# A change to a kernel

A Trainium2 kernel in raw Bass. Each change is traced through the code before it is run; then its result is given, and at the end why.

## The inputs

The reference program's inputs, by name, type and shape:

~~~text
L0_attn_hidden_states: float32 [8, 512, 128]
L0_attn_Wq: float32 [128, 128]
L0_attn_bq: float32 [128]
L0_attn_Wk: float32 [128, 128]
L0_attn_bk: float32 [128]
L0_attn_Wv: float32 [128, 128]
L0_attn_bv: float32 [128]
L0_attn_Wo: float32 [128, 128]
L0_attn_bo: float32 [128]
L0_attn_lambda_q1: float32 [16]
L0_attn_lambda_k1: float32 [16]
L0_attn_lambda_q2: float32 [16]
L0_attn_lambda_k2: float32 [16]
L0_attn_ln_w: float32 [128]
L0_attn_ln_b: float32 [128]
L0_ffn_W1: float32 [8, 128, 512]
L0_ffn_b1: float32 [8, 512]
L0_ffn_W2: float32 [8, 512, 128]
L0_ffn_b2: float32 [8, 128]
~~~

## The kernel

This version passes the check below. Parts that the changes do not touch are left out, as marked.

~~~python
import concourse.bass as bass
from concourse import mybir
from contextlib import ExitStack
F32 = mybir.dt.float32
BF16 = mybir.dt.bfloat16
I32 = mybir.dt.int32
ALU = mybir.AluOpType
ACT = mybir.ActivationFunctionType
AX = mybir.AxisListType
P = 128
B, S, D = 8, 512, 128
HEADS, HD = 8, 16
HALF = HEADS // 2
C = S // P
NT = B * C
EXP = 8
FF = 4 * D
FC = FF // P
FT = NT + (EXP * (P - 1)) // P
LAM_INIT = 0.8
OUT_SCALE = 1.0 - LAM_INIT
EPS = 1e-5
SCALE = 1.0 / HD ** 0.5
PARTS = 3
Q_PART = [0, 1, 2, 0, 1, 0]
K_PART = [0, 0, 0, 1, 1, 2]
MAX_ROW = len(Q_PART) * HD
KROWS = MAX_ROW + PARTS
VW = 32
STK = 3
PR = 8
T_B2, T_W1, T_B1 = 0, D, D + FF
TW = D + FF + FC
LAG = 24
FFN_FIRST = 26.0
FFN_PACE = 5.0
H1, D0, D1 = 1.01, 3.3, 3.85
TT = 1.1
STATS_AT = (-31, -30.9, -30.5, -28.5, -27.5, -25.1, -25.0, -24.9)
SHIFT_AT = (-30.7, -30.3, -28.6, -27.4, -25.05, -24.95, -24.85, -24.8)
NORM_AT = (-30, -29.8, -28.4, -26.2, -24.9, -24.7, -24.75, -24.6)
POOL_NORM = (6, 7)
QKV_AT = (-27, 4, 40, 72, 104, 136, 168, 200)
GATHER_PACE = 3.9
EXP_OFF, PV_OFF = 0.2, 3.5
Z_SLACK = 4
FOLD_AT = 20
GATE_STEPS = 4
POOL_FINISH = (5, 6)
DVE_FINISH = tuple(b for b in range(B) if b not in POOL_FINISH)
FINISH_AT = (8.1, 8.2, 12.1, 12.2, 14.5, 8.1, 8.2, 18)
ROUTE_AT = (-22, -21, -20)
ROWS_AT = (-19, -18.9, -18.8, -18.7)
INVERT_AT = -18
EXPERTS_AT = tuple(-22.5 + 0.05 * e for e in range(EXP))
ROW_GROUPS = 4
RING = 3
WB = 3
XS = 3
def schedule():
    steps = []
    def at(time, *step):
        steps.append((time, len(steps), step))
    for b in range(B):
        at(STATS_AT[b], "stats", b)
        at(SHIFT_AT[b], "shift", b)
        at(NORM_AT[b], "norm", b)
        at(NORM_AT[b] + 0.01, "store_xn", b)
        qkv = QKV_AT[b]
        at(qkv, "transpose_x", b)
        at(qkv + 3 if b else -26, "project", b, 0)
        at(qkv + 7 if b else -25.9, "project", b, 1)
        at(qkv + 5 if b else -25.6, "split", b, 0)
        at(qkv + 9 if b else -25.5, "split", b, 1)
        at(32 * b + LAG - 27.8 if b else FOLD_AT + 0.2, "values", b)
        for j in range(4):
            at(qkv + (9.5, 11, 14, 15.5)[j] if b else -23 + 0.1 * j, "stack", b, j)
        for n in range(32 * b, 32 * b + 32):
            at(n, "score", n)
            at(n + LAG + EXP_OFF, "exp", n)
            if n % 4 == 3:
                at(n + LAG + PV_OFF, "pv", n // 4)
        for grp in (2 * b, 2 * b + 1):
# ... lines 84 to 86 left out
            at(16 * grp + LAG + 22.2, "turn_o", grp)
        at(32 * b + LAG + 39.5, "norm_o", b)
        slack = Z_SLACK if b < B - 1 else 0
        at(32 * b + LAG + 43.8 + slack, "scale_o", b)
        at(32 * b + LAG + 46.3 + slack, "turn_z", b)
        at(32 * b + LAG + 49.3 + slack, "project_o", b)
    at(-29.7, "fold_qk")
    for e in range(EXP):
        at(EXPERTS_AT[e], "load_expert", e)
    at(EXPERTS_AT[-1] + 0.01, "ones")
    at(FOLD_AT, "fold")
    at(FOLD_AT + 0.1, "bias_o")
    at(FOLD_AT + 0.5, "b1")
    at(FOLD_AT + 0.6, "table")
    for i in range(3):
        at(ROUTE_AT[i], "route", i)
    at(ROWS_AT[0] - 0.1, "tokens")
    for q in range(ROW_GROUPS):
        at(ROWS_AT[q], "rows", q)
    at(INVERT_AT, "invert")
    t = FFN_FIRST
    for f in range(FT):
        at(t - 6, "load_tile", f)
# ... lines 110 to 119 left out
    last = 32 * B + LAG
# ... lines 121 to 124 left out
def gated_attention_moe(nc, x, wq, bq, wk, bk, wv, bv, wo, bo, lq1, lk1, lq2, lk2,
                        ln_w, ln_b, w1, b1, w2, b2, out):
    steps = schedule()
    uses, fills = {}, {}
# ... lines 129 to 138 left out
    xn_rows = nc.dram_tensor("xn_rows", (NT * P, D), F32, kind="Internal").ap()
    sorted_y = nc.dram_tensor("sorted_y", (FT * P, D), F32, kind="Internal").ap()
    ctx = ExitStack()
    with ctx:
        def sb(name, shape, dt=F32):
            return ctx.enter_context(nc.sbuf_tensor(name, shape, dt))
        def bank(name):
            return ctx.enter_context(nc.psum_tensor(name, [P, 512], F32))
        def sem(name):
            return ctx.enter_context(nc.semaphore(name))
        ident = sb("ident", [P, P])
        before = sb("before", [P, P])
        ones = sb("ones", [P, P])
        iota_bf = sb("iota_bf", [P, P], BF16)
        row_of = sb("row_of", [P, 1])
        iota = sb("iota", [P, 40])
        neg_half = sb("neg_half", [P, C])
        wq_sb = sb("wq_sb", [P, D])
        wk_sb = sb("wk_sb", [P, D])
        wv_sb = sb("wv_sb", [P, D])
        wo_sb = sb("wo_sb", [P, D])
        wqk = sb("wqk", [P, 2, D])
        qk_bias = sb("qk_bias", [P, 2])
# ... lines 162 to 175 left out
        table = sb("table", [P, (EXP + 1) * TW])
# ... lines 177 to 179 left out
        stats = sb("stats", [P, C, 6])
        mv = sb("mv", [P, NT, 2])
        var_eps = sb("var_eps", [P, NT])
        rstd = sb("rstd", [P, NT])
        shift = sb("shift", [P, NT])
        xT = sb("xT", [P, 2, S])
        parts = sb("parts", [P, 2, PARTS, S], BF16)
        rest = sb("rest", [P, 2, S])
# ... lines 188 to 194 left out
        ident_bf = sb("ident_bf", [P, P], BF16)
# ... lines 196 to 203 left out
        var_eps_o = sb("var_eps_o", [P, C])
        rstd_o = sb("rstd_o", [P, C])
# ... lines 206 to 220 left out
        base = sb("base", [P, EXP])
        slot_f = sb("slot_f", [P, NT])
        slot = sb("slot", [P, NT], I32)
        texp_f = sb("texp_f", [P, FT])
        texp = sb("texp", [P, FT], I32)
        inverse = sb("inverse", [P, FT], I32)
        xs = sb("xs", [P, XS, D])
        xsT = sb("xsT", [P, 2, P])
        pair = sb("pair", [P, WB, 2 * TW])
        x_again = table[:, 0:NT * D].rearrange("p (t d) -> p t d", d=D)
        hT = sb("hT", [P, 2, 2 * FC, P])
        work = hT[:, :, :, :].rearrange("p a k n -> p (a k n)")
        cmp = work[:, 0:512]
# ... lines 234 to 238 left out
        slot_tile_i = work[:, 1936:1936 + NT].bitcast(I32)
        slot_row = work[:, 1968:1968 + NT]
        slot_tile = work[:, 2000:2000 + NT]
# ... lines 242 to 244 left out
        at_row = flat_pair[:, 0:NT * P // 2].bitcast(BF16).rearrange("p (t r) -> p t r", r=P)
        token = (flat_pair[:, NT * P // 2:NT * P // 2 + NT * FT].bitcast(BF16)
                 .rearrange("p (t k f) -> p t k f", k=2, f=FT))
# ... lines 248 to 252 left out
        consts_ready = sem("consts_ready")
# ... lines 254 to 257 left out
        shift_ready = sem("shift_ready")
# ... lines 259 to 263 left out
        qk_loaded = sem("qk_loaded")
        qk_folded = sem("qk_folded")
# ... lines 266 to 269 left out
        stats_ready = sem("stats_ready")
        rstd_ready = sem("rstd_ready")
        xn_ready = [sem(f"xn_ready{b}") for b in range(B)]
        shared_filled = sem("shared_filled")
        counts_read = sem("counts_read")
        xT_ready = sem("xT_ready")
        high_ready = sem("high_ready")
        rest_ready = sem("rest_ready")
        mid_ready = sem("mid_ready")
        low_ready = sem("low_ready")
# ... lines 280 to 296 left out
        z_ready = sem("z_ready")
        zT_ready = sem("zT_ready")
        s_ready = sem("s_ready")
        xn_stored = sem("xn_stored")
        slots_ready = sem("slots_ready")
        at_row_ready = sem("at_row_ready")
        token_ready = sem("token_ready")
        inverse_ready = sem("inverse_ready")
        count_ready = sem("count_ready")
        seen_ready = sem("seen_ready")
        texp_ready = sem("texp_ready")
        tile_loaded = [sem(f"tile_loaded{i}") for i in range(XS)]
        pair_loaded = [sem(f"pair_loaded{i}") for i in range(WB)]
        xsT_ready = sem("xsT_ready")
# ... lines 311 to 321 left out
        block = ctx.enter_context(nc.Block())
        def row(ap):
            return ap.rearrange("(a n) -> a n", a=1)
        SMALL = 6
        def finish(eng, ops, b, link):
            eng.wait_ge(gate_ready, b * GATE_STEPS // B + 1)
            eng.wait_ge(x_reloaded[b], 16)
            eng.wait_ge(s_ready, b + 1)
            tok = slice(C * b, C * b + C)
            link(ops.tensor_tensor(s_sb[:, tok, :], s_sb[:, tok, :], yg[:, tok, :], ALU.mult))
            return ops.tensor_tensor(s_sb[:, tok, :], s_sb[:, tok, :], x_again[:, tok, :], ALU.add)
        @block.sync
        def _(sp):
            def load_x(b):
                sp.dma_start(xin[:, C * b:C * b + C, :], x_v[b]).then_inc(x_loaded[b], 16)
            for b in range(B):
                load_x(b)
            sp.dma_start(wv_sb[:, :], wv).then_inc(small_loaded, 16)
# ... lines 340 to 345 left out
            w2_tab = w2_sb[:, :].rearrange("p (e c n) -> p e c n", c=FC, n=D)
            def stack(queue, b, j):
                i, half = divmod(j, 2)
                dst, order = ((qs, Q_PART), (ks, K_PART))[i]
                for blk in range(3 * half, 3 * half + 3):
                    queue.dma_start(dst[blk * HD:(blk + 1) * HD, b % STK, :, :],
                                    parts[:, i, order[blk], :]).then_inc(stacked[b % STK], 16)
            for s in steps:
                kind = s[0]
                if kind == "stack":
                    b, j = s[1:]
                    sp.wait_ge(low_ready, 2 * b + j // 2 + 1)
                    if b >= STK:
                        sp.wait_ge(exp_done, 32 * (b - STK + 1))
# ... lines 360 to 399 left out
                elif kind == "reload_x":
                    for i in range(WB):
                        sp.wait_ge(pair_loaded[i], 16 * len(range(i, FT, WB)))
                    for b in range(B):
                        sp.dma_start(x_again[:, C * b:C * b + C, :], x_v[b]).then_inc(x_reloaded[b], 16)
                elif kind == "finish":
                    b = s[1]
                    if b in POOL_FINISH:
                        sp.wait_ge(pool_out_ready, POOL_FINISH.index(b) + 1)
                    else:
                        sp.wait_ge(out_ready, DVE_FINISH.index(b) + 1)
                    sp.dma_start(out_v[b], s_sb[:, C * b:C * b + C, :]).then_inc(out_stored, 16)
            sp.wait_ge(out_stored, 16 * B)
        @block.gpsimd
        def _(pool):
            chain = [0]
            def link(ins):
                chain[0] += 1
                ins.then_inc(pool_chain, 1)
                pool.wait_ge(pool_chain, chain[0])
            g = nc.gpsimd
            link(g.memset(ident[:, :], 0.0))
            link(g.affine_select(out=ident[:, :], in_=ident[:, :], compare_op=ALU.not_equal, fill=1.0,
                                 base=0, pattern=[[-1, P]], channel_multiplier=1))
            link(g.memset(ones[:, :], 1.0))
            link(g.affine_select(out=before[:, :], in_=ones[:, :], compare_op=ALU.is_gt, fill=0.0,
                                 base=0, pattern=[[1, P]], channel_multiplier=-1))
            g.memset(neg_half[:, :], -0.5).then_inc(consts_ready, 1)
            link(g.iota(iota_i, pattern=[[1, P]], base=0, channel_multiplier=0))
            g.tensor_copy(iota_bf[:, :], iota_i)
            g.tensor_copy(iota[:, :], iota_i[:, 0:40])
            link(g.iota(row_of_i, pattern=[[0, 1]], base=0, channel_multiplier=NT))
            g.tensor_copy(row_of[:, :], row_of_i).then_inc(iota_ready, 1)
            for s in steps:
                kind = s[0]
                if kind == "stats":
                    b = s[1]
                    tok = slice(C * b, C * b + C)
                    pool.wait_ge(stats_ready, b + 1)
                    link(g.tensor_scalar(var_eps[:, tok], mv[:, tok, 1], EPS, None, ALU.add))
                    g.tensor_tensor(rstd[:, tok], var_eps[:, tok], neg_half[:, :], ALU.pow).then_inc(rstd_ready, 1)
                elif kind == "norm" and s[1] in POOL_NORM:
                    b = s[1]
                    pool.wait_ge(shift_ready, b + 1)
                    for t in range(C * b, C * b + C):
                        last = g.tensor_scalar(xn[:, t, :], xin[:, t, :], rstd[:, t:t + 1], shift[:, t:t + 1],
                                               ALU.mult, ALU.add)
                    last.then_inc(xn_ready[b], 1)
                elif kind == "table":
                    pool.wait_ge(expert_loaded, 16 * 3 * (EXP + 1))
                    tab = table[:, :].rearrange("p (e w) -> p e w", e=EXP + 1)
                    g.tensor_tensor(tab[:, 0:EXP, T_B2:T_B2 + D], tab[:, 0:EXP, T_B2:T_B2 + D],
                                    tab[:, 1:EXP + 1, T_B2:T_B2 + D], ALU.add).then_inc(table_ready, 1)
                elif kind == "load_tile":
                    f = s[1]
                    if f == 0:
                        pool.wait_ge(inverse_ready, 1)
                        pool.wait_ge(xn_stored, 16 * B)
                    if f >= XS:
                        pool.wait_ge(xsT_ready, f - XS + 1)
                    pool.indirect_dma_start(
                        xs[:, f % XS, :], None, xn_rows,
                        bass.IndirectOffsetOnAxis(ap=inverse[:, f:f + 1], axis=0)).then_inc(tile_loaded[f % XS], 16)
                elif kind == "split" and s[1] >= 2:
                    b, i = s[1:]
                    n = 2 * b + i
                    pool.wait_ge(rest_ready, n + 1)
                    if b >= 1:
                        pool.wait_ge(stacked[(b - 1) % STK], 12 * 16 * ((b - 1) // STK + 1))
                    g.tensor_copy(parts[:, i, 1, :], rest[:, i, :]).then_inc(mid_ready, 1)
                    pool.wait_ge(mid_ready, n + 1)
                    g.tensor_tensor(parts[:, i, 2, :], rest[:, i, :], parts[:, i, 1, :],
                                    ALU.subtract).then_inc(low_ready, 1)
                elif kind == "norm_o":
                    b = s[1]
                    pool.wait_ge(stats_o_ready, b + 1)
                    if b >= 1:
                        pool.wait_ge(z_ready, b)
                    link(g.tensor_scalar(var_eps_o[:, :], mv_o[:, :, 1], EPS, None, ALU.add))
                    link(g.tensor_tensor(rstd_o[:, :], var_eps_o[:, :], neg_half[:, :], ALU.pow))
                    link(g.tensor_scalar(shift_o[:, :], mv_o[:, :, 0], -1.0, None, ALU.mult))
                    g.tensor_tensor(shift_o[:, :], shift_o[:, :], rstd_o[:, :], ALU.mult).then_inc(rstd_o_ready, 1)
                elif kind == "finish" and s[1] in POOL_FINISH:
                    finish(pool, g, s[1], link).then_inc(pool_out_ready, 1)
                elif kind == "gather":
                    if s[1] == 0:
                        for i in range(2):
                            pool.wait_ge(y_stored[i], 16 * len(range(i, FT, 2)))
                        pool.wait_ge(slots_ready, 1)
                    for t in range(C * s[1], C * s[1] + C):
                        pool.indirect_dma_start(
# ... lines 491 to 493 left out
        def _(act):
            a = nc.scalar
            act.dma_start(wq_sb[:, :], wq).then_inc(qk_loaded, 16)
            act.dma_start(wk_sb[:, :], wk).then_inc(qk_loaded, 16)
            for i, vec in enumerate((bq, bk)):
                act.dma_start(qk_bias[:, i:i + 1], vec.rearrange("(h d) -> d h", d=HD),
                              allow_slow_non_contiguous=True).then_inc(qk_loaded, 16)
            act.dma_start(lams[:, 0, :], row(lq1).to_broadcast([P, HD])).then_inc(lam_dots, 16)
            act.dma_start(lams[:, 1, :], row(lq2).to_broadcast([P, HD])).then_inc(lam_dots, 16)
            act.dma_start(lams[:, 2, :], row(lk1).to_broadcast([P, HD])).then_inc(lam_dots, 16)
            act.dma_start(lams[:, 3, :], row(lk2).to_broadcast([P, HD])).then_inc(lam_dots, 16)
            act.dma_start(b1_rows[:, :], b1.rearrange("e (c p) -> (e c) p", p=P)).then_inc(b1_loaded, 16)
            for s in steps:
                kind = s[0]
                shared = ring[uses[s] % RING] if s in uses else None
                if kind == "norm" and s[1] not in POOL_NORM:
                    b = s[1]
                    act.wait_ge(shift_ready, b + 1)
                    for t in range(C * b, C * b + C):
                        last = a.activation(xn[:, t, :], xin[:, t, :], ACT.Identity,
                                            bias=shift[:, t:t + 1], scale=rstd[:, t:t + 1])
                    last.then_inc(xn_ready[b], 1)
                elif kind == "fold":
                    act.wait_ge(lam_dots, 65)
                    a.activation(lam_exp[:, :], lam_dot[:, :], ACT.Exp).then_inc(lam_exps, 1)
                elif kind == "project":
                    b, i = s[1:]
                    act.wait_ge(shared_filled, fills[s])
                    if b == 0:
                        act.wait_ge(qk_loaded, 16 * 4)
                    if b >= 1:
                        act.wait_ge(stacked[(b - 1) % STK], 12 * 16 * ((b - 1) // STK + 1))
                    a.activation(parts[:, i, 0, :], shared[:, :], ACT.Identity,
                                 bias=qk_bias[:, i:i + 1]).then_inc(high_ready, 1)
                elif kind == "split" and s[1] < 2:
                    b, i = s[1:]
                    act.wait_ge(rest_ready, 2 * b + i + 1)
                    a.activation(parts[:, i, 1, :], rest[:, i, :], ACT.Copy).then_inc(mid_ready, 1)
                elif kind == "exp":
                    n = s[1]
                    act.wait_ge(exp_filled, n + 1)
                    if n >= PR:
                        act.wait_ge(pv_done, (n - PR) // 4 + 1)
                    a.activation(probs[:, n % PR, :], exp_bank[n % 2][:, :], ACT.Exp,
                                 scale=SCALE).then_inc(exp_done, 1)
# ... lines 539 to 565 left out
        def _(dve):
            v = nc.vector
            chain = [0]
            def link(ins):
                chain[0] += 1
                ins.then_inc(dve_chain, 1)
                dve.wait_ge(dve_chain, chain[0])
# ... lines 573 to 576 left out
            def fold():
                dve.wait_ge(lam_dots, 64)
                link(v.tensor_tensor(lam_prod[:, :, :], lams[:, 0:2, :], lams[:, 2:4, :], ALU.mult))
                v.tensor_reduce(lam_dot[:, :], lam_prod[:, :, :], AX.X, ALU.add).then_inc(lam_dots, 1)
                dve.wait_ge(lam_exps, 1)
                link(v.tensor_tensor(neg_lam[:, :], lam_exp[:, 1:2], lam_exp[:, 0:1], ALU.subtract))
                link(v.tensor_scalar(neg_lam[:, :], neg_lam[:, :], -LAM_INIT, None, ALU.add))
                dve.wait_ge(small_loaded, 16 * SMALL)
                w = HALF * HD
                v.scalar_tensor_tensor(wv_eff[:, :], wv_sb[:, w:2 * w], neg_lam[:, 0:1], wv_sb[:, 0:w],
                                       ALU.mult, ALU.add)
                v.scalar_tensor_tensor(bv_eff[:, :], bv_sb[:, w:2 * w], neg_lam[:, 0:1], bv_sb[:, 0:w],
                                       ALU.mult, ALU.add)
                link(v.tensor_scalar(wo_eff[:, :], wo_sb[:, :], lnw_sb[:, 0:1], OUT_SCALE, ALU.mult, ALU.mult))
                v.tensor_scalar(lnb_wide[:, :], ones[:, :], lnb_sb[:, 0:1], OUT_SCALE,
                                ALU.mult, ALU.mult).then_inc(folded, 1)
            def count_groups():
                dve.wait_ge(iota_ready, 1)
                two = cmp[:, 0:2 * NT].rearrange("p (t k) -> p t k", k=2)
                link(v.tensor_tensor(two, xin[:, :, 0:2], rstd[:, :].unsqueeze(2).to_broadcast([P, NT, 2]), ALU.mult))
                link(v.tensor_tensor(two, two, shift[:, :].unsqueeze(2).to_broadcast([P, NT, 2]), ALU.add))
                link(v.tensor_tensor(v01[:, :], two[:, :, 0], two[:, :, 1], ALU.add))
                link(v.scalar_tensor_tensor(v_abs[:, :], v01[:, :], -1.0, v01[:, :], ALU.mult, ALU.max))
                c3 = cmp[:, 0:NT * 15].rearrange("p (t k) -> p t k", k=15)
                link(v.tensor_tensor(c3, v_abs[:, :].unsqueeze(2).to_broadcast([P, NT, 15]),
                                     iota[:, 1:16].unsqueeze(1).to_broadcast([P, NT, 15]), ALU.is_ge))
                link(v.tensor_reduce(n_abs[:, :], c3, AX.X, ALU.add))
                link(v.tensor_scalar(sign[:, :], v01[:, :], 0.0, 2.0, ALU.is_ge, ALU.mult))
                link(v.scalar_tensor_tensor(h[:, :], sign[:, :], -1.0, n_abs[:, :], ALU.add, ALU.mult))
                v.tensor_scalar(wrap[:, 0, :], h[:, :], 0.0, 8.0, ALU.is_lt, ALU.mult)
                v.tensor_scalar(wrap[:, 1, :], h[:, :], -8.0, 8.0, ALU.is_lt, ALU.mult)
                link(v.tensor_scalar(wrap[:, 2, :], h[:, :], 8.0, -8.0, ALU.is_ge, ALU.mult))
                for i in range(3):
                    link(v.tensor_tensor(h[:, :], h[:, :], wrap[:, i, :], ALU.add))
                link(v.tensor_tensor(onehot[:, :, :], h[:, :].unsqueeze(1).to_broadcast([P, EXP, NT]),
                                     iota[:, 0:EXP].unsqueeze(2).to_broadcast([P, EXP, NT]), ALU.is_equal))
                v.tensor_reduce(count[:, :], onehot[:, :, :], AX.X, ALU.add).then_inc(count_ready, 1)
                flat = work[:, 768:1024]
                link(v.tensor_tensor_scan(flat, work[:, 512:768], zeros,
                                          0.0, ALU.add, ALU.add))
                v.tensor_tensor(seen[:, :, :], seen[:, :, :], onehot[:, :, :], ALU.subtract).then_inc(seen_ready, 1)
            def make_slots(fill, shared):
                dve.wait_ge(shared_filled, fill)
# ... lines 620 to 626 left out
                v.scalar_tensor_tensor(base[:, :], tile_base[:, :], float(P), shared[:, 0:EXP],
                                       ALU.mult, ALU.add).then_inc(counts_read, 1)
                dve.wait_ge(counts_read, 1)
                dve.wait_ge(seen_ready, 1)
# ... lines 631 to 634 left out
                link(v.tensor_reduce(slot_f[:, :], seen[:, :, :].rearrange("p e t -> p t e"), AX.X, ALU.add))
                v.tensor_copy(slot[:, :], slot_f[:, :]).then_inc(slots_ready, 1)
                dve.wait_ge(slots_ready, 1)
                v.tensor_scalar(slot_row_i, slot[:, :], P - 1, None, ALU.bitwise_and)
                link(v.tensor_scalar(slot_tile_i, slot[:, :], 7, None, ALU.logical_shift_right))
                v.tensor_copy(slot_row, slot_row_i)
                link(v.tensor_copy(slot_tile, slot_tile_i))
            def find_tokens():
                link(v.tensor_tensor(in_tile, slot_tile.unsqueeze(2).to_broadcast([P, NT, FT]),
                                     iota[:, 0:FT].unsqueeze(1).to_broadcast([P, NT, FT]), ALU.is_equal))
                v.tensor_tensor(token[:, :, 0, :], in_tile,
                                iota[:, 0:NT].unsqueeze(2).to_broadcast([P, NT, FT]), ALU.mult)
                v.tensor_scalar(token[:, :, 1, :], in_tile, row_of[:, 0:1], None, ALU.mult).then_inc(token_ready, 1)
            def find_rows(q):
                for t in range(NT // ROW_GROUPS * q, NT // ROW_GROUPS * (q + 1)):
                    last = v.tensor_scalar(at_row[:, t, :], iota_bf[:, :], slot_row[:, t:t + 1], None, ALU.is_equal)
                last.then_inc(at_row_ready, 1)
            def tile_experts():
                c1 = cmp[:, 0:FT * (EXP - 1)].rearrange("p (f e) -> p f e", e=EXP - 1)
                link(v.tensor_tensor(c1, iota[:, 0:FT].unsqueeze(2).to_broadcast([P, FT, EXP - 1]),
                                     tile_base[:, 1:EXP].unsqueeze(1).to_broadcast([P, FT, EXP - 1]), ALU.is_ge))
                link(v.tensor_reduce(texp_f[:, :], c1, AX.X, ALU.add))
                v.tensor_copy(texp[:, :], texp_f[:, :]).then_inc(texp_ready, 1)
            for s in steps:
                kind = s[0]
                shared = ring[uses[s] % RING] if s in uses else None
                if kind == "stats":
                    b = s[1]
                    dve.wait_ge(x_loaded[b], 16)
                    if b >= 1:
                        dve.wait_ge(stats_ready, b)
                    for c in range(C):
                        last = v.bn_stats(stats[:, c, :], xin[:, C * b + c, :])
                    link(last)
                    for c in range(C):
                        last = v.bn_aggr(mv[:, C * b + c, :], stats[:, c, :])
                    last.then_inc(stats_ready, 1)
                elif kind == "shift":
                    b = s[1]
                    tok = slice(C * b, C * b + C)
                    dve.wait_ge(rstd_ready, b + 1)
                    dve.wait_ge(stats_ready, b + 1)
                    v.scalar_tensor_tensor(shift[:, tok], mv[:, tok, 0], -1.0, rstd[:, tok],
                                           ALU.mult, ALU.mult).then_inc(shift_ready, 1)
                elif kind == "transpose_x":
                    b = s[1]
                    dve.wait_ge(shared_filled, fills[s])
                    if b >= 2:
                        dve.wait_ge(shared_filled, fills[("values", b - 2)])
                    v.tensor_copy(xT[:, b % 2, :], shared[:, :]).then_inc(xT_ready, 1)
                elif kind == "project":
                    b, i = s[1:]
                    dve.wait_ge(high_ready, 2 * b + i + 1)
                    if b >= 1:
                        dve.wait_ge(low_ready, 2 * b + i - 1)
                    v.scalar_tensor_tensor(rest[:, i, :], shared[:, :], qk_bias[:, i:i + 1], parts[:, i, 0, :],
                                           ALU.add, ALU.subtract).then_inc(rest_ready, 1)
                elif kind == "split" and s[1] < 2:
                    b, i = s[1:]
                    dve.wait_ge(mid_ready, 2 * b + i + 1)
                    v.tensor_tensor(parts[:, i, 2, :], rest[:, i, :], parts[:, i, 1, :],
                                    ALU.subtract).then_inc(low_ready, 1)
                elif kind == "values":
                    b = s[1]
                    dve.wait_ge(shared_filled, fills[s])
                    if b >= 2:
                        dve.wait_ge(pv_done, 8 * (b - 1))
                    w = HALF * HD
                    v.tensor_tensor(va[:, b % 2, :, :, 0:HD],
                                    shared[:, 0:C * w].rearrange("p (c i d) -> p c i d", c=C, d=HD),
                                    bv_eff[:, :].rearrange("p (i d) -> p i d", d=HD).unsqueeze(1)
                                    .to_broadcast([P, C, HALF, HD]), ALU.add).then_inc(va_ready, 1)
                elif kind == "score":
                    n = s[1]
# ... lines 709 to 763 left out
                elif kind == "scale_o":
                    b = s[1]
                    dve.wait_ge(rstd_o_ready, b + 1)
                    if b >= 1:
                        dve.wait_ge(shared_filled, fills[("turn_z", b - 1)])
                    for c in range(C):
                        last = v.tensor_scalar(z[:, c, :], attn[:, b % 2, c, :], rstd_o[:, c:c + 1],
                                               shift_o[:, c:c + 1], ALU.mult, ALU.add)
                    last.then_inc(z_ready, 1)
                elif kind == "project_o":
                    b = s[1]
                    dve.wait_ge(shared_filled, fills[s])
                    dve.wait_ge(xn_ready[b], 1)
                    if b == 0:
                        dve.wait_ge(bias_ready, 1)
                    v.tensor_tensor(s_sb[:, C * b:C * b + C, :], shared[:, :].rearrange("p (c n) -> p c n", c=C),
                                    bo_eff[:, :].unsqueeze(1).to_broadcast([P, C, D]), ALU.add).then_inc(s_ready, 1)
                elif kind == "fold_qk":
                    dve.wait_ge(consts_ready, 1)
                    v.tensor_copy(ident_bf[:, :], ident[:, :])
                    dve.wait_ge(qk_loaded, 16 * 4)
                    for i, w in enumerate((wq_sb, wk_sb)):
                        last = v.tensor_copy(wqk[:, i, :].rearrange("p (d h) -> p h d", d=HD),
                                             w[:, :].rearrange("p (h d) -> p h d", d=HD))
                    last.then_inc(qk_folded, 1)
                elif kind == "fold":
                    fold()
                elif kind == "bias_o":
                    dve.wait_ge(shared_filled, fills[s])
                    v.tensor_tensor(bo_eff[:, :], shared[:, 0:D], bo_sb[:, :], ALU.add).then_inc(bias_ready, 1)
                elif kind == "tokens":
                    find_tokens()
                elif kind == "rows":
                    find_rows(s[1])
                elif kind == "invert":
                    dve.wait_ge(shared_filled, fills[s])
                    v.tensor_copy(inverse[:, :], shared[:, 0:FT]).then_inc(inverse_ready, 1)
                elif kind == "route":
                    if s[1] == 0:
                        count_groups()
                    elif s[1] == 1:
                        make_slots(fills[s], shared)
                    else:
                        tile_experts()
                elif kind == "turn_tile":
                    f = s[1]
                    dve.wait_ge(shared_filled, fills[s])
                    if f >= 2:
                        dve.wait_ge(shared_filled, fills[("hidden", f - 2, 1)])
                    v.tensor_copy(xsT[:, f % 2, :], shared[:, 0:P]).then_inc(xsT_ready, 1)
                elif kind == "hidden" and s[2] == 1:
                    f = s[1]
                    dve.wait_ge(shared_filled, fills[s])
                    if f >= 2:
                        dve.wait_ge(shared_filled, fills[("down", f - 2)])
                    for c in range(FC):
                        last = v.tensor_scalar(hT[:, f % 2, FC + c, :], shared[:, c * P:(c + 1) * P],
# ... lines 821 to 823 left out
                elif kind == "down":
                    f = s[1]
                    dve.wait_ge(shared_filled, fills[s])
                    if f >= 2:
                        dve.wait_ge(y_stored[f % 2], 16 * (f // 2))
# ... lines 829 to 833 left out
        def _(pe):
            t = nc.tensor
            def free(use):
                if use >= RING:
                    pe.wait_ge(*reader[use - RING])
# ... lines 839 to 859 left out
            for s in steps:
# ... lines 861 to 946 left out
                elif kind == "turn_z":
                    pe.wait_ge(z_ready, s[1] + 1)
                    free(uses[s])
                    for c in range(C):
                        last = t.transpose(shared[:, c * P:(c + 1) * P], z[:, c, :], ident[:, :])
                    last.then_inc(shared_filled, 1)
                elif kind == "project_o":
                    pe.wait_ge(zT_ready, s[1] + 1)
                    free(uses[s])
                    for c in range(C):
# ... lines 957 to 959 left out
                elif kind == "route" and s[1] == 1:
                    pe.wait_ge(count_ready, 1)
                    free(uses[s])
                    t.matmul(shared[:, 0:EXP], before[:, :], count[:, :], start=True, stop=True)
                    t.matmul(shared[:, EXP:2 * EXP], ones[:, :], count[:, :], start=True, stop=True).then_inc(shared_filled, 1)
                elif kind == "invert":
                    pe.wait_ge(token_ready, 1)
                    free(uses[s])
                    for q in range(ROW_GROUPS):
                        pe.wait_ge(at_row_ready, q + 1)
                        for tok in range(NT // ROW_GROUPS * q, NT // ROW_GROUPS * (q + 1)):
                            for k in range(2):
                                last = t.matmul(shared[:, 0:FT], at_row[:, tok, :], token[:, tok, k, :],
                                                start=(tok == 0 and k == 0), stop=(tok == NT - 1 and k == 1))
                    last.then_inc(shared_filled, 1)
                elif kind == "turn_tile":
                    f = s[1]
                    pe.wait_ge(tile_loaded[f % XS], 16 * (f // XS + 1))
                    free(uses[s])
                    t.transpose(shared[:, 0:P], xs[:, f % XS, :], ident[:, :]).then_inc(shared_filled, 1)
                elif kind == "hidden":
                    f, j = s[1:]
                    if j == 0:
                        pe.wait_ge(pair_loaded[f % WB], 16 * (f // WB + 1))
                        pe.wait_ge(xsT_ready, f + 1)
                    free(uses[s])
                    for c in range(FC):
# ... lines 987 to 990 left out
                elif kind in ("down_first", "down"):
# ... lines 992 to 995 left out
                    w2_at = [pe.snap(e * FF + k * D) for k in ks_of]
                    pe.wait_ge(hid_ready[half], f + 1)
                    if half == 0:
                        free(uses[s])
# ... lines 1000 to 1004 left out
_INS = ["L0_attn_hidden_states", "L0_attn_Wq", "L0_attn_bq", "L0_attn_Wk", "L0_attn_bk", "L0_attn_Wv", "L0_attn_bv",
        "L0_attn_Wo", "L0_attn_bo", "L0_attn_lambda_q1", "L0_attn_lambda_k1", "L0_attn_lambda_q2",
        "L0_attn_lambda_k2", "L0_attn_ln_w", "L0_attn_ln_b", "L0_ffn_W1", "L0_ffn_b1", "L0_ffn_W2", "L0_ffn_b2"]
_OUTS = [((8, 512, 128), "float32")]
def kernel(**inputs):
# ... lines 1010 to 1015 left out
    for name in _INS:
        a = _np.ascontiguousarray(inputs[name])
        arrays[f"in_{name}_dram"] = a
        args.append(nc.dram_tensor(f"in_{name}_dram", a.shape, _mybir.dt.from_np(a.dtype), kind="ExternalInput").ap())
    for i, (shape, dtype) in enumerate(_OUTS):
        dt = _mybir.dt.from_np(_np.dtype(dtype))
        args.append(nc.dram_tensor(f"out_{i}_dram", shape, dt, kind="ExternalOutput").ap())
# ... lines 1023 to 1026 left out
~~~

## The check

Each version is built for the chip and then run in the instruction-level simulator with its race detector on. The run must end, and the outputs must be finite and agree with the reference within bounds. A version can fail by a data race, a semaphore race, a deadlock, NaN or inf, wrong values, a read of memory that it has not written, or a refusal by the build. The simulator fills memory that was never written with NaN and refuses most reads of bytes that still belong to an earlier tile.

## Change 1, to the kernel above

~~~diff
--- before.py
+++ after.py
@@ -32,27 +32,34 @@
 T_B2, T_W1, T_B1 = 0, D, D + FF
 TW = D + FF + FC
 LAG = 24
-FFN_FIRST = 26.0
-FFN_PACE = 5.0
+LN_GROUPS = ((0, 1), (1, 4), (4, 8))
+POOL_NORM = (6, 7)
+STATS_AT = (-60, -59, -58, -57, -55, -54, -52, -50)
+SHIFT_AT = (-58.5, -56.5, -49)
+NORM_AT = (-58, -56, -55.8, -55.6, -48.5, -48.4, -48.6, -48.3)
+FOLD_QK_AT = -61
+QKV_AT = (-57.9, 4, 40, 72, 104, 136, 168, 200)
+FIRST_PROJECT = (-57.5, -57.4)
+FIRST_SPLIT = (-53, -51)
+FIRST_STACK = (-45.0, -44.9, -44.8, -44.7)
+ROUTE_AT = (-47, -46, -40.5)
+TOKENS_AT = -45
+ROWS_AT = (-44, -43, -43.9, -42.9)
+POOL_ROWS = (2, 3)
+INVERT_AT = -40
+EXPERTS_AT = (-46, -45.9, -45.8, -44.6, -44.5, -44.4, -44.3, -44.2)
+FFN_FIRST = 6.0
+FFN_PACE = 5.6
 H1, D0, D1 = 1.01, 3.3, 3.85
-TT = 1.1
-STATS_AT = (-31, -30.9, -30.5, -28.5, -27.5, -25.1, -25.0, -24.9)
-SHIFT_AT = (-30.7, -30.3, -28.6, -27.4, -25.05, -24.95, -24.85, -24.8)
-NORM_AT = (-30, -29.8, -28.4, -26.2, -24.9, -24.7, -24.75, -24.6)
-POOL_NORM = (6, 7)
-QKV_AT = (-27, 4, 40, 72, 104, 136, 168, 200)
+TT = 1.5
+EXP_OFF, PV_OFF = 0.2, 3.5
 GATHER_PACE = 3.9
-EXP_OFF, PV_OFF = 0.2, 3.5
 Z_SLACK = 4
-FOLD_AT = 20
+FOLD_AT = 9
 GATE_STEPS = 4
 POOL_FINISH = (5, 6)
 DVE_FINISH = tuple(b for b in range(B) if b not in POOL_FINISH)
 FINISH_AT = (8.1, 8.2, 12.1, 12.2, 14.5, 8.1, 8.2, 18)
-ROUTE_AT = (-22, -21, -20)
-ROWS_AT = (-19, -18.9, -18.8, -18.7)
-INVERT_AT = -18
-EXPERTS_AT = tuple(-22.5 + 0.05 * e for e in range(EXP))
 ROW_GROUPS = 4
 RING = 3
 WB = 3
@@ -63,18 +70,16 @@
         steps.append((time, len(steps), step))
     for b in range(B):
         at(STATS_AT[b], "stats", b)
-        at(SHIFT_AT[b], "shift", b)
         at(NORM_AT[b], "norm", b)
         at(NORM_AT[b] + 0.01, "store_xn", b)
         qkv = QKV_AT[b]
         at(qkv, "transpose_x", b)
-        at(qkv + 3 if b else -26, "project", b, 0)
-        at(qkv + 7 if b else -25.9, "project", b, 1)
-        at(qkv + 5 if b else -25.6, "split", b, 0)
-        at(qkv + 9 if b else -25.5, "split", b, 1)
+        for i in range(2):
+            at(qkv + 3 + 4 * i if b else FIRST_PROJECT[i], "project", b, i)
+            at(qkv + 5 + 4 * i if b else FIRST_SPLIT[i], "split", b, i)
         at(32 * b + LAG - 27.8 if b else FOLD_AT + 0.2, "values", b)
         for j in range(4):
-            at(qkv + (9.5, 11, 14, 15.5)[j] if b else -23 + 0.1 * j, "stack", b, j)
+            at(qkv + (9.5, 11, 14, 15.5)[j] if b else FIRST_STACK[j], "stack", b, j)
         for n in range(32 * b, 32 * b + 32):
             at(n, "score", n)
             at(n + LAG + EXP_OFF, "exp", n)
@@ -90,7 +95,9 @@
         at(32 * b + LAG + 43.8 + slack, "scale_o", b)
         at(32 * b + LAG + 46.3 + slack, "turn_z", b)
         at(32 * b + LAG + 49.3 + slack, "project_o", b)
-    at(-29.7, "fold_qk")
+    for g in range(len(LN_GROUPS)):
+        at(SHIFT_AT[g], "shift", g)
+    at(FOLD_QK_AT, "fold_qk")
     for e in range(EXP):
         at(EXPERTS_AT[e], "load_expert", e)
     at(EXPERTS_AT[-1] + 0.01, "ones")
@@ -100,7 +107,7 @@
     at(FOLD_AT + 0.6, "table")
     for i in range(3):
         at(ROUTE_AT[i], "route", i)
-    at(ROWS_AT[0] - 0.1, "tokens")
+    at(TOKENS_AT, "tokens")
     for q in range(ROW_GROUPS):
         at(ROWS_AT[q], "rows", q)
     at(INVERT_AT, "invert")
@@ -152,7 +159,7 @@
         iota_bf = sb("iota_bf", [P, P], BF16)
         row_of = sb("row_of", [P, 1])
         iota = sb("iota", [P, 40])
-        neg_half = sb("neg_half", [P, C])
+        neg_half = sb("neg_half", [P, NT])
         wq_sb = sb("wq_sb", [P, D])
         wk_sb = sb("wk_sb", [P, D])
         wv_sb = sb("wv_sb", [P, D])
@@ -224,6 +231,7 @@
         texp_f = sb("texp_f", [P, FT])
         texp = sb("texp", [P, FT], I32)
         inverse = sb("inverse", [P, FT], I32)
+        inverse_f = sb("inverse_f", [P, FT])
         xs = sb("xs", [P, XS, D])
         xsT = sb("xsT", [P, 2, P])
         pair = sb("pair", [P, WB, 2 * TW])
@@ -300,7 +308,9 @@
         xn_stored = sem("xn_stored")
         slots_ready = sem("slots_ready")
         at_row_ready = sem("at_row_ready")
+        pool_row_ready = sem("pool_row_ready")
         token_ready = sem("token_ready")
+        slots_split = sem("slots_split")
         inverse_ready = sem("inverse_ready")
         count_ready = sem("count_ready")
         seen_ready = sem("seen_ready")
@@ -330,6 +340,11 @@
             tok = slice(C * b, C * b + C)
             link(ops.tensor_tensor(s_sb[:, tok, :], s_sb[:, tok, :], yg[:, tok, :], ALU.mult))
             return ops.tensor_tensor(s_sb[:, tok, :], s_sb[:, tok, :], x_again[:, tok, :], ALU.add)
+        def find_rows(eng, ops, q):
+            eng.wait_ge(slots_split, 1)
+            for t in range(NT // ROW_GROUPS * q, NT // ROW_GROUPS * (q + 1)):
+                last = ops.tensor_scalar(at_row[:, t, :], iota_bf[:, :], slot_row[:, t:t + 1], None, ALU.is_equal)
+            return last
         @block.sync
         def _(sp):
             def load_x(b):
@@ -424,6 +439,7 @@
             link(g.memset(ones[:, :], 1.0))
             link(g.affine_select(out=before[:, :], in_=ones[:, :], compare_op=ALU.is_gt, fill=0.0,
                                  base=0, pattern=[[1, P]], channel_multiplier=-1))
+            g.tensor_copy(ident_bf[:, :], ident[:, :])
             g.memset(neg_half[:, :], -0.5).then_inc(consts_ready, 1)
             link(g.iota(iota_i, pattern=[[1, P]], base=0, channel_multiplier=0))
             g.tensor_copy(iota_bf[:, :], iota_i)
@@ -432,19 +448,22 @@
             g.tensor_copy(row_of[:, :], row_of_i).then_inc(iota_ready, 1)
             for s in steps:
                 kind = s[0]
-                if kind == "stats":
-                    b = s[1]
-                    tok = slice(C * b, C * b + C)
-                    pool.wait_ge(stats_ready, b + 1)
+                if kind == "shift":
+                    first, end = LN_GROUPS[s[1]]
+                    tok = slice(C * first, C * end)
+                    pool.wait_ge(stats_ready, end)
                     link(g.tensor_scalar(var_eps[:, tok], mv[:, tok, 1], EPS, None, ALU.add))
-                    g.tensor_tensor(rstd[:, tok], var_eps[:, tok], neg_half[:, :], ALU.pow).then_inc(rstd_ready, 1)
+                    g.tensor_tensor(rstd[:, tok], var_eps[:, tok], neg_half[:, 0:C * (end - first)],
+                                    ALU.pow).then_inc(rstd_ready, 1)
                 elif kind == "norm" and s[1] in POOL_NORM:
                     b = s[1]
-                    pool.wait_ge(shift_ready, b + 1)
+                    pool.wait_ge(shift_ready, 1 + [b >= end for _, end in LN_GROUPS].index(False))
                     for t in range(C * b, C * b + C):
                         last = g.tensor_scalar(xn[:, t, :], xin[:, t, :], rstd[:, t:t + 1], shift[:, t:t + 1],
                                                ALU.mult, ALU.add)
                     last.then_inc(xn_ready[b], 1)
+                elif kind == "rows" and s[1] in POOL_ROWS:
+                    find_rows(pool, g, s[1]).then_inc(pool_row_ready, 1)
                 elif kind == "table":
                     pool.wait_ge(expert_loaded, 16 * 3 * (EXP + 1))
                     tab = table[:, :].rearrange("p (e w) -> p e w", e=EXP + 1)
@@ -460,6 +479,11 @@
                     pool.indirect_dma_start(
                         xs[:, f % XS, :], None, xn_rows,
                         bass.IndirectOffsetOnAxis(ap=inverse[:, f:f + 1], axis=0)).then_inc(tile_loaded[f % XS], 16)
+                elif kind == "split" and s[1] == 0:
+                    i = s[2]
+                    pool.wait_ge(mid_ready, i + 1)
+                    g.tensor_tensor(parts[:, i, 2, :], rest[:, i, :], parts[:, i, 1, :],
+                                    ALU.subtract).then_inc(low_ready, 1)
                 elif kind == "split" and s[1] >= 2:
                     b, i = s[1:]
                     n = 2 * b + i
@@ -476,7 +500,7 @@
                     if b >= 1:
                         pool.wait_ge(z_ready, b)
                     link(g.tensor_scalar(var_eps_o[:, :], mv_o[:, :, 1], EPS, None, ALU.add))
-                    link(g.tensor_tensor(rstd_o[:, :], var_eps_o[:, :], neg_half[:, :], ALU.pow))
+                    link(g.tensor_tensor(rstd_o[:, :], var_eps_o[:, :], neg_half[:, 0:C], ALU.pow))
                     link(g.tensor_scalar(shift_o[:, :], mv_o[:, :, 0], -1.0, None, ALU.mult))
                     g.tensor_tensor(shift_o[:, :], shift_o[:, :], rstd_o[:, :], ALU.mult).then_inc(rstd_o_ready, 1)
                 elif kind == "finish" and s[1] in POOL_FINISH:
@@ -506,9 +530,18 @@
             for s in steps:
                 kind = s[0]
                 shared = ring[uses[s] % RING] if s in uses else None
-                if kind == "norm" and s[1] not in POOL_NORM:
-                    b = s[1]
-                    act.wait_ge(shift_ready, b + 1)
+                if kind == "fold_qk":
+                    act.wait_ge(qk_loaded, 16 * 4)
+                    for i, w in enumerate((wq_sb, wk_sb)):
+                        last = a.activation(wqk[:, i, :].rearrange("p (d h) -> p h d", d=HD),
+                                            w[:, :].rearrange("p (h d) -> p h d", d=HD), ACT.Copy)
+                    last.then_inc(qk_folded, 1)
+                elif kind == "transpose_x" and s[1] == 0:
+                    act.wait_ge(shared_filled, fills[s])
+                    a.activation(xT[:, 0, :], shared[:, :], ACT.Copy).then_inc(xT_ready, 1)
+                elif kind == "norm" and s[1] not in POOL_NORM:
+                    b = s[1]
+                    act.wait_ge(shift_ready, 1 + [b >= end for _, end in LN_GROUPS].index(False))
                     for t in range(C * b, C * b + C):
                         last = a.activation(xn[:, t, :], xin[:, t, :], ACT.Identity,
                                             bias=shift[:, t:t + 1], scale=rstd[:, t:t + 1])
@@ -638,17 +671,14 @@
                 v.tensor_scalar(slot_row_i, slot[:, :], P - 1, None, ALU.bitwise_and)
                 link(v.tensor_scalar(slot_tile_i, slot[:, :], 7, None, ALU.logical_shift_right))
                 v.tensor_copy(slot_row, slot_row_i)
-                link(v.tensor_copy(slot_tile, slot_tile_i))
+                v.tensor_copy(slot_tile, slot_tile_i).then_inc(slots_split, 1)
             def find_tokens():
+                dve.wait_ge(slots_split, 1)
                 link(v.tensor_tensor(in_tile, slot_tile.unsqueeze(2).to_broadcast([P, NT, FT]),
                                      iota[:, 0:FT].unsqueeze(1).to_broadcast([P, NT, FT]), ALU.is_equal))
                 v.tensor_tensor(token[:, :, 0, :], in_tile,
                                 iota[:, 0:NT].unsqueeze(2).to_broadcast([P, NT, FT]), ALU.mult)
                 v.tensor_scalar(token[:, :, 1, :], in_tile, row_of[:, 0:1], None, ALU.mult).then_inc(token_ready, 1)
-            def find_rows(q):
-                for t in range(NT // ROW_GROUPS * q, NT // ROW_GROUPS * (q + 1)):
-                    last = v.tensor_scalar(at_row[:, t, :], iota_bf[:, :], slot_row[:, t:t + 1], None, ALU.is_equal)
-                last.then_inc(at_row_ready, 1)
             def tile_experts():
                 c1 = cmp[:, 0:FT * (EXP - 1)].rearrange("p (f e) -> p f e", e=EXP - 1)
                 link(v.tensor_tensor(c1, iota[:, 0:FT].unsqueeze(2).to_broadcast([P, FT, EXP - 1]),
@@ -670,13 +700,14 @@
                         last = v.bn_aggr(mv[:, C * b + c, :], stats[:, c, :])
                     last.then_inc(stats_ready, 1)
                 elif kind == "shift":
-                    b = s[1]
-                    tok = slice(C * b, C * b + C)
-                    dve.wait_ge(rstd_ready, b + 1)
-                    dve.wait_ge(stats_ready, b + 1)
+                    g = s[1]
+                    first, end = LN_GROUPS[g]
+                    tok = slice(C * first, C * end)
+                    dve.wait_ge(rstd_ready, g + 1)
+                    dve.wait_ge(stats_ready, end)
                     v.scalar_tensor_tensor(shift[:, tok], mv[:, tok, 0], -1.0, rstd[:, tok],
                                            ALU.mult, ALU.mult).then_inc(shift_ready, 1)
-                elif kind == "transpose_x":
+                elif kind == "transpose_x" and s[1] >= 1:
                     b = s[1]
                     dve.wait_ge(shared_filled, fills[s])
                     if b >= 2:
@@ -689,7 +720,7 @@
                         dve.wait_ge(low_ready, 2 * b + i - 1)
                     v.scalar_tensor_tensor(rest[:, i, :], shared[:, :], qk_bias[:, i:i + 1], parts[:, i, 0, :],
                                            ALU.add, ALU.subtract).then_inc(rest_ready, 1)
-                elif kind == "split" and s[1] < 2:
+                elif kind == "split" and s[1] == 1:
                     b, i = s[1:]
                     dve.wait_ge(mid_ready, 2 * b + i + 1)
                     v.tensor_tensor(parts[:, i, 2, :], rest[:, i, :], parts[:, i, 1, :],
@@ -778,14 +809,6 @@
                         dve.wait_ge(bias_ready, 1)
                     v.tensor_tensor(s_sb[:, C * b:C * b + C, :], shared[:, :].rearrange("p (c n) -> p c n", c=C),
                                     bo_eff[:, :].unsqueeze(1).to_broadcast([P, C, D]), ALU.add).then_inc(s_ready, 1)
-                elif kind == "fold_qk":
-                    dve.wait_ge(consts_ready, 1)
-                    v.tensor_copy(ident_bf[:, :], ident[:, :])
-                    dve.wait_ge(qk_loaded, 16 * 4)
-                    for i, w in enumerate((wq_sb, wk_sb)):
-                        last = v.tensor_copy(wqk[:, i, :].rearrange("p (d h) -> p h d", d=HD),
-                                             w[:, :].rearrange("p (h d) -> p h d", d=HD))
-                    last.then_inc(qk_folded, 1)
                 elif kind == "fold":
                     fold()
                 elif kind == "bias_o":
@@ -793,11 +816,13 @@
                     v.tensor_tensor(bo_eff[:, :], shared[:, 0:D], bo_sb[:, :], ALU.add).then_inc(bias_ready, 1)
                 elif kind == "tokens":
                     find_tokens()
-                elif kind == "rows":
-                    find_rows(s[1])
+                elif kind == "rows" and s[1] not in POOL_ROWS:
+                    find_rows(dve, v, s[1]).then_inc(at_row_ready, 1)
                 elif kind == "invert":
                     dve.wait_ge(shared_filled, fills[s])
-                    v.tensor_copy(inverse[:, :], shared[:, 0:FT]).then_inc(inverse_ready, 1)
+                    link(v.tensor_reduce(inverse_f[:, :], shared[:, 0:2 * FT].rearrange("p (k f) -> p f k", k=2),
+                                         AX.X, ALU.add))
+                    v.tensor_copy(inverse[:, :], inverse_f[:, :]).then_inc(inverse_ready, 1)
                 elif kind == "route":
                     if s[1] == 0:
                         count_groups()
@@ -966,11 +991,14 @@
                     pe.wait_ge(token_ready, 1)
                     free(uses[s])
                     for q in range(ROW_GROUPS):
-                        pe.wait_ge(at_row_ready, q + 1)
+                        if q in POOL_ROWS:
+                            pe.wait_ge(pool_row_ready, POOL_ROWS.index(q) + 1)
+                        else:
+                            pe.wait_ge(at_row_ready, q + 1)
                         for tok in range(NT // ROW_GROUPS * q, NT // ROW_GROUPS * (q + 1)):
-                            for k in range(2):
-                                last = t.matmul(shared[:, 0:FT], at_row[:, tok, :], token[:, tok, k, :],
-                                                start=(tok == 0 and k == 0), stop=(tok == NT - 1 and k == 1))
+                            last = t.matmul(shared[:, 0:2 * FT], at_row[:, tok, :],
+                                            token[:, tok, :, :].rearrange("p k f -> p (k f)"),
+                                            start=(tok == 0), stop=(tok == NT - 1))
                     last.then_inc(shared_filled, 1)
                 elif kind == "turn_tile":
                     f = s[1]
~~~

### Trace

1. The diff, in order.
   - Constants: LN_GROUPS ((0,1),(1,4),(4,8)), new times, POOL_ROWS (2,3), FFN_FIRST 26 to 6, FOLD_AT 20 to 9.
   - schedule: "shift" per group, "tokens" at TOKENS_AT.
   - neg_half widens to [P, 32]; inverse_f [P, 39] is added.
   - Semaphores pool_row_ready and slots_split are added; find_rows becomes shared.
   - Pool writes ident_bf, computes rstd per group, takes row groups 2 and 3 and the low part of split b=0.
   - ACT takes fold_qk and transpose_x 0.
   - DVE: slots_split replaces a link, shift goes per group, and invert reduces before copying.
   - PE: one 78-column matmul per token replaces two of 39.

2. Do the groups deliver every statistic in time? Pool waits `stats_ready, end`, which is 1, 4, 8. DVE issues stats 0 at -60 before shift 0 at -58.5, stats 3 at -57 before shift 1 at -56.5, and stats 7 at -50 before shift 2 at -49. The widest neg_half slice is 16 columns of 32. DVE then waits `rstd_ready, g + 1`. No DVE wait precedes its own producer.

3. Does norm wait for its own group? The index expression gives 1 for b=0, 2 for b=1 to 3, and 3 for b=4 to 7. shift_ready reaches 3. Pool norm 6 and 7 at -48.6 and -48.3 come after Pool's shift 2. ACT reads rstd behind shift_ready, and DVE signalled that only after rstd_ready. Each batch names the right count.

4. Which waits left with DVE's fold_qk? They are consts_ready and qk_loaded. DVE reads qk_bias in "project", now behind high_ready, which ACT increments after `act.wait_ge(qk_loaded, 16 * 4)`. DVE reads ones in fold(), behind iota_ready, taken earlier in count_groups. Pool increments iota_ready after the ones memset and several chain waits. Both removals are covered by other edges.

5. Who orders ident_bf for its readers? Pool copies from ident after the linked affine_select, and the following memset increments consts_ready. PE's opening waits are left out. ACT's fold_qk itself waits for all four loads of wq, wk and the biases before writing wqk; qk_folded still reaches 1.

6. Can xT_ready be met by the wrong increment, now that ACT gives the first and DVE the rest? DVE's transpose_x 1 needs PE's fill at step 4, and project 0 stands at -57.5. PE's project body is left out, but xT[:, 0] has to be waited for there. On that order ACT's increment precedes DVE's first. ACT's PSUM read waits for `fills[s]`.

7. low_ready now comes from Pool (b=0), DVE (b=1), then Pool. Could DVE's third increment come before Pool's first two? DVE's split (1,0) needs mid_ready 3, from ACT after rest_ready 3. That needs high_ready 3, and ACT gives it only after `stacked[(b - 1) % STK]` reaches 192. SP issues those stacks behind low_ready 1 and 2. The order is forced. Pool reads rest[:, i] after mid_ready i+1, itself behind rest_ready; DVE rewrites rest for b=1 only behind low_ready 1 and 2.

8. Is there a cycle among the early waits? Pool split (0,0) at -53 waits for ACT split at -53, which follows ACT norm 3 at -55.6. That needs shift 1, which needs Pool's shift 1 at -56.5, ahead of Pool's split. DVE project 0 at -57.5 needs ACT project 0, which needs only early PE work and transpose_x 0. Pool shift 2 follows its splits, and those need nothing from stats 4 to 7. No cycle appears.

9. Pool find_rows reads iota_bf, written by Pool before later chain waits, and slot_row, whose copy precedes the slots_split increment on DVE. The operands are SBUF, bf16 in and out, with an fp32 per-partition scalar. Times on Pool are -43.9 for q=2 and -42.9 for q=3, matching pool_row_ready 1 and 2. DVE gives at_row_ready 1 and 2 for q=0 and q=1. PE waits in that pattern.

10. Does the wider invert compute the same sum? token[:, tok] is [2, 39], contiguous, giving N=78 in one bank. start is set only at tok=0, stop at tok=31. Column f holds tile-index terms and column 39+f row terms; `"p (k f) -> p f k"` adds them. row_of reaches 127*32 = 4064, seven significant bits, exact in bf16. The reduce has one PSUM input, writes fp32 and is linked before the int copy. inverse_ready follows both.

11. Route 2 now runs at -40.5, after tokens and rows. c1 takes 273 columns of cmp. The place of in_tile lies in left-out lines. If they overlap, the token products read and the compare writes later on DVE, a strict FIFO by the Trainium skill. slot_row at 1968 to 1999 is outside cmp, so Pool's reads do not meet c1. One open question remains about a write after a read on one engine.

12. FFN_FIRST 6 now precedes FOLD_AT 9, where 26 once followed 20. "b1" stands at 9.5 and "table" at 9.6, while load_tile 0 is at 0. Pool has only load_tile 0 and 1 before "table", and neither waits for xsT_ready since f < XS, so Pool itself is not stuck. PE's hidden waits for pair_loaded; if hidden 0 comes before PE's b1 work and the pair load needs that work, PE would wait on itself. The times of hidden, the pair load's waits and the b1 body are left out (schedule, kernel), so the cycle cannot be formed from printed lines.

13. Can the pair loads or hT writes overwrite routing scratch early? at_row and token lie in pair, and PE finishes reading both before the invert fill that leads to inverse_ready. The pair-load guard is left out. hT writes come after tile 0's gather, which waits for inverse_ready, and that follows both row producers.

14. Weighing: every printed handover closes. The riskiest new access is Pool's read of slot_row and write of at_row, closed by `eng.wait_ge(slots_split, 1)` and `pe.wait_ge(pool_row_ready, POOL_ROWS.index(q) + 1)`. The main remaining danger is the early FFN start against b1, which would show as a deadlock; it rests on unseen lines. The forecast is that the version passes, with moderate confidence.

Verdict before the run: it passes the check (chance of passing: 58 in 100).

### Result

The version deadlocked.

~~~text
DeadlockException: Deadlock detected!
simulate(): machine quiescent with 10 timeline(s) still parked — deadlock:
  Core 0: SP waits for DVE, DVE waits for PE, PE waits for SP.
  Core 0: SP is stuck at I-134 (TensorLoad, kernel.py:409): b1_ready (Sem158) is 0 and must be >= 1. DVE I-2960 (TensorCopy, kernel.py:769) would add 1, but comes 22 instructions after I-2924, where DVE is stuck.
  Core 0: DVE is stuck at I-2924 (TensorReduce, kernel.py:744): score_filled (Sem153) is 7 and must be >= 8. PE I-4551 (Matmult, kernel.py:925) would add 1, but comes 5 instructions after I-4545, where PE is stuck; 248 more instructions would add to it.
  Core 0: PE is stuck at I-4545 (EventSemaphore, just before kernel.py:1016): pair_loaded0 (Sem183) is 0 and must be >= 16. SP I-148 (DMACopy, kernel.py:410) would add 16, but comes 4 instructions after I-134, where SP is stuck; 12 more instructions would add to it.
  Core 0: ACT is stuck at I-1584 (Activation, kernel.py:589): shared_filled (Sem141) is 7 and must be >= 8. PE I-4549 (Matmult, kernel.py:1016) would add 1, but comes 4 instructions after I-4545, where PE is stuck; 232 more instructions would add to it.
  Core 0
~~~

## Trying a fix

Step 12 found it. SP needs `b1_ready` 1 (0), from DVE I-2960; DVE needs `score_filled` 8 (7) from PE, which awaits `pair_loaded0` 16 (0) from SP. `FFN_FIRST = 6.0` outran `FOLD_AT = 9`. Only "b1" must move earlier; Pool reaches "table" without PE. The message is cut.

~~~diff
--- before.py
+++ after.py
@@ -104,5 +104,5 @@
     at(FOLD_AT, "fold")
     at(FOLD_AT + 0.1, "bias_o")
-    at(FOLD_AT + 0.5, "b1")
+    at(FFN_FIRST - 1.0, "b1")
     at(FOLD_AT + 0.6, "table")
     for i in range(3):
~~~

At time 5, "b1" needs scores only up to 5, so DVE can raise `b1_ready` before PE reaches the first pair wait. All engines take the new order from `schedule()`. The risks are ring fills or readers that likely follow that order in left-out lines, an unseen dependence of the b1 body on the fold, and a later fault hidden by this stop. None shows in printed code, so a pass is more likely than not. Chance of passing: 77 in 100.

The patched version passed the check.

The pass confirms that "b1" at `FFN_FIRST - 1.0` ends the cycle; a chip did not run it. It cures the fault and gives up only the late place of "b1", now between scores 5 and 6. "Pool reaches "table" without PE" is false: load_tile 0 waits `inverse_ready`, which follows PE's invert fill at -40. "Step 12 found it" says too much: the step named the early FFN start against "b1", but neither SP nor DVE. The forecast rested on left-out lines: the ring bookkeeping, the body of "b1" and the time of the first "hidden".

## Why change 1 failed

The rule is in the code and the message: each engine runs its steps in list order, so a step that another engine waits for must not stand behind a wait for work that the other engine does only after its own wait. Before the change "b1" stood at 20.5 and `FFN_FIRST` at 26, which kept it ahead of the first tile. A chip would likely hang too: the Trainium skill, on debugging hangs, lists unsatisfiable semaphore waits as a cause.

The trace in hindsight. Step 12 stood at the right place. It noted that `FFN_FIRST = 6.0` precedes "b1" at 9.5, then pictured PE waiting on itself and left the cycle open because the lines were not printed. The reported cycle runs through SP and DVE, and DVE's scores, one per time unit, were never set against 9.5.

Printed lines pointed to it. `T_B1` is a column of the table, and each slot of `pair` holds two entries of `TW`. In "reload_x", SP waits for every `pair_loaded` before overwriting `x_again`, a view of `table`, so pair loads likely read the table. PE's "hidden" needs the pair. The "table" step is different: Pool's work ahead of it needs nothing that PE does after tile 0 begins, and the patched version passes with it still at 9.6.

Step 8 looked for cycles only among the early waits. Step 14 did name the early FFN start against "b1" as a possible deadlock, yet forecast a pass. Step 8's "needs only early PE work and transpose_x 0" also passed over ACT's own norm 0 at -58, which waits for shift 0; that did no harm here. Step 11 ended with a question left open about a write after a read on one engine.

To carry over. When a change moves a consumer's start time in a list that every engine walks in order, compare it with the times of all steps that prepare its data, and follow each preparing engine's earlier waits back to the consumer's engine.
